# Conditioned LSTM with residual, then masked causal multi-head attention and projection

A Trainium2 kernel in raw Bass, and a series of changes to it. Each change is traced through the code, then its result is given.

The kernel first computes all gate inputs into `xp_dram`, then runs 1024 LSTM steps in phases of 128 positions; each phase has eight bodies of 16 steps. In phases 1 to 8, counted from 0, each body also starts one attention tile (four heads of one batch row) over the positions that earlier phases finished, with a softmax that subtracts its maximum. The tensor engine fills the gate banks `gp`, the score banks `S`, `PV` and the shared bank `misc`; the vector engine transposes gates, updates the cell and takes maxima; the scalar engine does Tanh, Exp and copies; sync and Pool stage operands. Hand-written semaphores order everything, with waits for counts computed from the step number, the tile number `T` and the position of each use of `misc`.

## The inputs

The reference program's inputs, by name, type and shape:

~~~text
x: float32 [2, 1024, 256]
cond_1024: float32 [2, 256]
mask_Bx1x1xS_ff0: float32 [2, 1, 1, 1024]
L0_cond_Wx: float32 [256, 1024]
L0_cond_Wh: float32 [256, 1024]
L0_cond_b: float32 [1024]
L1_cond_c_attn_w: float32 [256, 768]
L1_cond_c_attn_b: float32 [768]
L1_cond_c_proj_w: float32 [256, 256]
L1_cond_c_proj_b: float32 [256]
L1_cond_uk_w: float32 [256, 256]
L1_cond_uk_b: float32 [256]
L1_cond_uv_w: float32 [256, 256]
L1_cond_uv_b: float32 [256]
~~~

## The kernel

This version passes the check below.

~~~python
from contextlib import ExitStack
import concourse.bass as bass
from concourse import mybir
F32 = mybir.dt.float32
BF16 = mybir.dt.bfloat16
ALU = mybir.AluOpType
ACT = mybir.ActivationFunctionType
AX = mybir.AxisListType.X
P = 128
BATCH, SEQ, D = 2, 1024, 256
HEADS, HDIM = 16, 16
KT = D // P
QUADS = 4
LANES = 32
GATES = 4
HALF = GATES * LANES
STEPS = 16
BLOCK = P
PHASES = SEQ // BLOCK
BODIES = BLOCK // STEPS
TILES = HEADS // QUADS
ROWS = STEPS // 2 * BATCH
CHUNK = 4
XCH = P // BATCH
MASK_ROW, MAX_ROW = HDIM, HDIM + 1
NEG = -1e30
SCALE = HDIM ** -0.5
def lstm_attention(nc, x_t, wx, wh, b_x, h0, w_qk, b_qk, w_v, b_v, w_p, b_p, w_uk, b_uk, w_uv, b_uv,
                   mask, ident_in, sel_in, tri_in, tri_t_in, head_col, head_row, out):
    ctx = ExitStack()
    with ctx:
        def sb(name, shape, dt=F32):
            return ctx.enter_context(nc.sbuf_tensor(name, shape, dt))
        def bank(name):
            return ctx.enter_context(nc.psum_tensor(name, [P, 512], F32))
        def sem(name):
            return ctx.enter_context(nc.semaphore(name))
        xp_dram = nc.dram_tensor("gate_inputs", (SEQ * BATCH, GATES * D), F32, kind="Internal").ap()
        xT = sb("xT", [P, KT, SEQ, BATCH])
        Wx = sb("Wx", [P, KT, GATES * D])
        Wh = sb("Wh", [P, KT, GATES * D])
        bx = sb("bx", [P, GATES * D])
        condT = sb("condT", [P, KT, BATCH])
        cond4 = sb("cond4", [P, KT, BATCH, QUADS])
        Wqk = sb("Wqk", [P, TILES, 2, KT, P])
        Bqk = sb("Bqk", [2, TILES, 2, P])
        Wv = sb("Wv", [P, KT, TILES, P])
        Bv = sb("Bv", [1, TILES, P])
        Wp = sb("Wp", [P, TILES, D])
        bp = sb("bp", [P, D])
        Wuk = sb("Wuk", [P, KT, TILES, P])
        Buk = sb("Buk", [1, TILES, P])
        Wuv = sb("Wuv", [P, KT, TILES, P])
        Buv = sb("Buv", [1, TILES, P])
        ones_mask = sb("ones_mask", [2, BATCH, SEQ])
        ident = sb("ident", [P, P])
        identh = sb("identh", [P, P], BF16)
        sel = sb("sel", [P, P])
        tri = sb("tri", [P, P])
        tri_t = sb("tri_t", [P, P])
        tri_th = sb("tri_th", [P, P], BF16)
        headc = sb("headc", [P, QUADS])
        headr = sb("headr", [QUADS, P])
        xp_st = [sb(f"xp_st{i}", [P, GATES * D]) for i in range(2)]
        Tsb = [sb(f"gates_t{b}", [P, HALF]) for b in range(KT)]
        G = [sb(f"gates{b}", [P, 2, GATES * BATCH + BATCH]) for b in range(KT)]
        UV = [sb(f"uv{b}", [P, 2 * BATCH]) for b in range(KT)]
        TC = [sb(f"tanh_c{b}", [P, BATCH]) for b in range(KT)]
        ring = sb("h2_ring", [P, STEPS, KT, BATCH])
        X1 = [sb(f"x1_{i}", [P, KT, BATCH, BLOCK]) for i in range(2)]
        xps = sb("xps", [P, 2, 512])
        kv_all = sb("kv_all", [P, BODIES, SEQ + PHASES * P])
        KIMG = sb("KIMG", [P, BODIES, QUADS])
        kimg = sb("kimg", [P, BODIES])
        VIMG = sb("VIMG", [QUADS, BODIES, P])
        wst = sb("wst", [P, 2, KT, P])
        bst = sb("bst", [2, 2, P])
        x1st = sb("x1st", [P, KT, BLOCK])
        kst = sb("kst", [P, SEQ])
        vst = sb("vst", [P, PHASES, P])
        kimg_st = sb("kimg_st", [P, QUADS])
        vimg_st = sb("vimg_st", [QUADS, P])
        qT = sb("qT", [P, BLOCK])
        qaug = sb("qaug", [P, BLOCK])
        mx = sb("mx", [P, QUADS, 4])
        MT = sb("MT", [P, P])
        junk = sb("junk", [P, QUADS, P])
        PT = sb("PT", [P, QUADS, PHASES, BLOCK])
        PTi = sb("PTi", [QUADS, BLOCK])
        oT = sb("oT", [P, BLOCK])
        rec = sb("rec", [P, BLOCK])
        OT = sb("OT", [P, BLOCK])
        OUT = [sb(f"out_rows{i}", [P, BATCH, D]) for i in range(2)]
        gp = [bank(f"gates_ps{b}") for b in range(KT)]
        S = [bank(f"scores_ps{j}") for j in range(QUADS)]
        PV = bank("pv_ps")
        misc = bank("misc_ps")
        def sems(text):
            return [sem(name) for name in text.split()]
        loaded, ones_set, scaled, ready = sems("loaded ones_set weights_scaled prologue_done")
        xp_mm, xp_add, img_mm, img_copied, img_made = sems("xp_mm xp_add img_mm img_copied img_made")
        xp_out = [sem(f"xp_out{i}") for i in range(2)]
        xp_in = [sem(f"gate_inputs_in{i}") for i in range(2)]
        x1_evac, wst_in, x1st_in, kst_in, vst_in, k_stored, out_stored = sems(
            "x1_evac wst_in x1st_in kst_in vst_in k_stored out_stored")
        bst_ready, kimg_ready, vimg_ready, vimg_used = sems("bst_ready kimg_ready vimg_ready vimg_used")
        misc_ready, misc_free = sems("misc_ready misc_free")
        p1_ready, p2_ready, exp_done = [[sem(f"{name}_{c}") for c in range(2)]
                                        for name in ("scores_ready", "scores_t_ready", "exp_done")]
        max0_done, max_done, mt_done, pv_ready, oT_ready, OT_ready = sems(
            "max0_done max_done mt_done pv_ready oT_ready OT_ready")
        g_ready, t_done, th_done, uv_done, c_done, tc_done, h_done = [
            [sem(f"{name}{b}") for b in range(KT)]
            for name in ("g_ready", "t_done", "th_done", "uv_done", "c_done", "tc_done", "h_done")]
        block = ctx.enter_context(nc.Block())
        LOADS = [(xT, x_t), (Wx, wx), (Wh, wh), (condT, h0), (Wqk, w_qk), (Bqk, b_qk), (Wv, w_v),
                 (Bv, b_v), (Wp, w_p), (Wuk, w_uk), (Buk, b_uk), (Wuv, w_uv), (Buv, b_uv),
                 (ident, ident_in), (sel, sel_in), (tri, tri_in), (tri_t, tri_t_in),
                 (headc, head_col), (headr, head_row)]
        N_LOAD = 16 * (len(LOADS) + 3)
        XPN = 2 * SEQ // XCH
        def inner(n):
            return 0 if isinstance(n, int) else 1
        def tiles_before(ph, n):
            return BODIES * (ph - 1) + n
        def late_tiles_before(ph, n):
            return BODIES * (ph - 1 - CHUNK) + n
        def wait(eng, semaphore, count):
            if not (isinstance(count, int) and count <= 0):
                eng.wait_ge(semaphore, count)
        def misc_use(ph, n, new, old, name):
            first = not inner(n)
            names = (["q", "k", "img1", "v"] + ["init"] * first + ["max"]) * new + ["sel"] * old + ["img2"] * new + ["proj"] * old
            before = 8 * tiles_before(ph, n) + (ph - 1) + inner(n) - 2 * (not (ph == 1 and first))
            return before + names.index(name)
        def chunks(blocks):
            return [(c, min(CHUNK, blocks - c)) for c in range(0, blocks, CHUNK)]
        def wait_exps(eng, ph, n):
            if (ph if inner(n) else ph - 1) > CHUNK:
                eng.wait_ge(exp_done[1], late_tiles_before(ph, n))
            else:
                wait(eng, exp_done[0], tiles_before(ph, n))
        def bodies(eng, body):
            with eng.Fori(0, BODIES) as n:
                body(0, n, 1, 0, 0)
            for ph in range(1, PHASES + 1):
                body(ph, 0, int(ph < PHASES), 1, int(ph > 1))
                with eng.Fori(1, BODIES) as n:
                    body(ph, n, int(ph < PHASES), 1, 1)
            body(PHASES + 1, 0, 0, 0, 1)
        @block.sync
        def _(sp):
            for dst, source in LOADS:
                sp.dma_start(dst[:], source).then_inc(loaded, 16)
            sp.dma_start(bx[:, :], b_x.partition_broadcast(P)).then_inc(loaded, 16)
            sp.dma_start(bp[:, :], b_p.partition_broadcast(P)).then_inc(loaded, 16)
            sp.wait_ge(ones_set, 1)
            sp.dma_start(ones_mask[1:2, :, :], mask).then_inc(loaded, 16)
            for c in range(XPN):
                sp.wait_ge(xp_add, c + 1)
                sp.dma_start(xp_dram[c // 2 * P:(c // 2 + 1) * P, c % 2 * 512:(c % 2 + 1) * 512],
                             xps[:, c % 2, :]).then_inc(xp_out[c % 2], 16)
            for half in range(2):
                sp.wait_ge(xp_out[half], 16 * (XPN // 2))
            sp.wait_ge(ready, 1)
            for half in range(2):
                sp.dma_start(xp_st[half][0:ROWS, :], xp_dram[half * ROWS:(half + 1) * ROWS, :]).then_inc(xp_in[half], 16)
            sp.wait_ge(loaded, N_LOAD)
            sp.dma_start(wst[:], Wqk[:, 0]).then_inc(wst_in, 16)
            def body(ph, n, lstm, new, old):
                t = BLOCK * ph + STEPS * n
                T = tiles_before(ph, n)
                cur, B = (ph - 1) % 2, ph
                row = sp.snap((t + STEPS) % SEQ * BATCH) if lstm else None
                batch, next_tile = (sp.snap(n // TILES), sp.snap((n + 1) % TILES)) if inner(n) else (0, 1)
                if new:
                    sp.wait_ge(x1_evac, 2 * BODIES * ph)
                    sp.dma_start(x1st[:], X1[cur][:, :, batch, :]).then_inc(x1st_in, 16)
                    if B > 1:
                        if not inner(n):
                            sp.wait_ge(k_stored, 16 * T)
                        if (B if inner(n) else B - 1) > CHUNK:
                            sp.wait_ge(p2_ready[1], late_tiles_before(ph, n))
                        else:
                            sp.wait_ge(p2_ready[0], T)
                        sp.dma_start(kst[:, 0:(B - 1) * BLOCK], kv_all[:, n, 0:(B - 1) * BLOCK]).then_inc(kst_in, 16)
                    if B < PHASES:
                        sp.wait_ge(misc_free, misc_use(ph, n, new, old, "k") + 1)
                        sp.dma_start(kv_all[:, n, (B - 1) * BLOCK:B * BLOCK],
                                     kst[:, (B - 1) * BLOCK:B * BLOCK]).then_inc(k_stored, 16)
                    sp.wait_ge(misc_ready, misc_use(ph, n, new, old, "k") + 1)
                    sp.dma_start(wst[:], Wqk[:, next_tile]).then_inc(wst_in, 16)
                if lstm:
                    sp.wait_ge(g_ready[1], t + STEPS // 2)
                    sp.dma_start(xp_st[0][0:ROWS, :], xp_dram[bass.ds(row, ROWS), :]).then_inc(xp_in[0], 16)
                if new:
                    sp.wait_ge(misc_free, misc_use(ph, n, new, old, "v") + 1)
                    wait(sp, pv_ready, T)
                    sp.dma_start(vst[:, 0:B, :].rearrange("p k m -> p (k m)"),
                                 kv_all[:, n, SEQ:SEQ + B * P]).then_inc(vst_in, 16)
                if lstm:
                    sp.wait_ge(g_ready[1], t + STEPS)
                    sp.dma_start(xp_st[1][0:ROWS, :], xp_dram[bass.ds(row + ROWS, ROWS), :]).then_inc(xp_in[1], 16)
                if old and not inner(n):
                    i = ph - 2
                    sp.wait_ge(misc_free, misc_use(ph, n, new, old, "proj") + 1)
                    for b in range(BATCH):
                        sp.dma_start(out[b, i * BLOCK:(i + 1) * BLOCK, :], OUT[i % 2][:, b, :]).then_inc(out_stored, 16)
            bodies(sp, body)
            sp.wait_ge(out_stored, 16 * BATCH * PHASES)
            sp.wait_ge(wst_in, 16 * (BODIES * PHASES + 1))
        @block.gpsimd
        def _(pool):
            nc.gpsimd.memset(ones_mask[:], 1.0).then_inc(ones_set, 1)
            pool.wait_ge(loaded, N_LOAD)
            pool.wait_ge(img_made, 2)
            nc.gpsimd.tensor_copy(bst[:], Bqk[:, 0]).then_inc(bst_ready, 1)
            nc.gpsimd.tensor_copy(kimg_st[:], KIMG[:, 0]).then_inc(kimg_ready, 1)
            def body(ph, n, lstm, new, old):
                if not new:
                    return
                pool.wait_ge(misc_ready, misc_use(ph, n, new, old, "k") + 1)
                nc.gpsimd.tensor_copy(bst[:], Bqk[:, (n + 1) % TILES]).then_inc(bst_ready, 1)
                wait(pool, vimg_used, tiles_before(ph, n))
                nc.gpsimd.tensor_copy(vimg_st[:], VIMG[:, n]).then_inc(vimg_ready, 1)
                pool.wait_ge(misc_ready, misc_use(ph, n, new, old, "img2") + 1)
                nc.gpsimd.tensor_copy(kimg_st[:], KIMG[:, (n + 1) % BODIES]).then_inc(kimg_ready, 1)
            bodies(pool, body)
        @block.tensor
        def _(pe):
            mm = nc.tensor.matmul
            def group(b, lhsT, rhs, start, stop):
                for j in range(QUADS):
                    lo = j * D + b * HALF
                    last = mm(gp[b][LANES * j:LANES * j + BATCH, 0:HALF], lhsT, rhs[:, lo:lo + HALF],
                              start=start, stop=stop, skip_group_check=True, tile_position=(0, LANES * j))
                return last
            def inject(step):
                half, k = divmod(step, STEPS // 2)
                for b in range(KT):
                    group(b, ident[:, BATCH * k:BATCH * k + BATCH], xp_st[half], True, False)
            pe.wait_ge(scaled, 1)
            for c in range(XPN):
                if c >= QUADS:
                    pe.wait_ge(xp_add, c - QUADS + 1)
                for k in range(KT):
                    last = mm(S[c % QUADS][:, :],
                              xT[:, k, c // 2 * XCH:(c // 2 + 1) * XCH, :].rearrange("p t b -> p (t b)"),
                              Wx[:, k, c % 2 * 512:(c % 2 + 1) * 512], start=k == 0, stop=k == KT - 1)
                last.then_inc(xp_mm, 1)
            pe.wait_ge(ready, 1)
            for tile in range(TILES):
                o = misc[:, BATCH * tile:BATCH * tile + BATCH]
                for k in range(KT):
                    mm(o, Wuk[:, k, tile, :], condT[:, k, :], start=k == 0, stop=False, skip_group_check=True)
                last = mm(o, Buk[:, tile, :], ones_mask[0:1, 0, 0:BATCH], start=False, stop=True, skip_group_check=True)
            last.then_inc(img_mm, 1)
            pe.wait_ge(xp_add, XPN)
            for b in range(BATCH):
                for k in range(KT):
                    mm(S[b][0:QUADS, :], cond4[:, k, b, :], Wuv[:, k].rearrange("p t m -> p (t m)"), start=k == 0, stop=False)
                last = mm(S[b][0:QUADS, :], ones_mask[0:1, 0, 0:QUADS], Buv[:].rearrange("p t m -> p (t m)"), start=False, stop=True)
            last.then_inc(img_mm, 1)
            pe.wait_ge(img_made, 2)
            pe.wait_ge(xp_in[0], 16)
            inject(0)
            def body(ph, n, lstm, new, old):
                t = BLOCK * ph + STEPS * n
                T = tiles_before(ph, n)
                cur, B = (ph - 1) % 2, ph
                Bold = ph if inner(n) else ph - 1
                mask_at = (B - 1) * BLOCK
                def open_misc(name):
                    wait(pe, misc_free, misc_use(ph, n, new, old, name))
                def quad(j):
                    return slice(LANES * j, LANES * (j + 1))
                def scores_t(c, blocks, total):
                    for kb in blocks:
                        col = (kb - c) * BLOCK
                        for j in range(QUADS):
                            last = mm(S[j][:, col:col + BLOCK], kst[quad(j), kb * BLOCK:(kb + 1) * BLOCK],
                                      qaug[quad(j), :], start=True, stop=kb != total - 1,
                                      skip_group_check=True, tile_position=(LANES * j, 0))
                        if kb == total - 1:
                            for j in range(QUADS):
                                last = mm(S[j][:, col:col + BLOCK], identh[:, :], tri_th[:, :], start=False,
                                          stop=True, skip_group_check=True)
                    return last
                def values(blocks, total):
                    for kb in blocks:
                        for j in range(QUADS):
                            last = mm(PV[quad(j), 0:BLOCK], vst[:, kb, quad(j)], PT[:, j, kb, :],
                                      start=False, stop=kb == total - 1, skip_group_check=True,
                                      tile_position=(0, LANES * j))
                    return last
                for st in range(STEPS):
                    if lstm:
                        for k in range(KT):
                            pe.wait_ge(h_done[k], t + st + 1)
                            for b in range(KT):
                                last = group(b, ring[:, (st - 1) % STEPS, k, :], Wh[:, k], False, k == KT - 1)
                                if k == KT - 1:
                                    last.then_inc(g_ready[b], 1)
                    if st == 0 and old and Bold > CHUNK + 2:
                        scores_t(CHUNK, range(CHUNK + 2, Bold), Bold).then_inc(p2_ready[1], 1)
                    if st in (1, 2) and new:
                        open_misc("q" if st == 1 else "k")
                        if st == 1:
                            pe.wait_ge(wst_in, 16 * (T + 1))
                            pe.wait_ge(bst_ready, T + 1)
                            pe.wait_ge(x1_evac, 2 * BODIES * ph)
                        for k in range(KT):
                            mm(misc[:, 0:BLOCK], wst[:, st - 1, k, :], X1[cur][:, k, n // TILES, :], start=k == 0, stop=False)
                        mm(misc[:, 0:BLOCK], bst[:, st - 1, :], ones_mask[:, n // TILES, mask_at:mask_at + BLOCK],
                           start=False, stop=True).then_inc(misc_ready, 1)
                    if st == 3 and new:
                        open_misc("img1")
                        pe.wait_ge(kimg_ready, T + 1)
                        mm(misc[:, 0:QUADS], qT[:, :], kimg_st[:, :], start=True, stop=True).then_inc(misc_ready, 1)
                        if B > 1:
                            pe.wait_ge(kst_in, 16 * (T - BODIES + 1))
                        wait_exps(pe, ph, n)
                    if new and (st == 3 or (st == 7 and B > CHUNK)):
                        half = int(st == 7)
                        c, nb = chunks(B)[half]
                        if half:
                            pe.wait_ge(max0_done, late_tiles_before(ph, n) + 1)
                        for j in range(QUADS):
                            last = mm(S[j][:, 0:nb * BLOCK], qT[quad(j), :], kst[quad(j), c * BLOCK:(c + nb) * BLOCK],
                                      start=True, stop=True, tile_position=(LANES * j, 0))
                        last.then_inc(p1_ready[half], 1)
                    if st == 4 and new:
                        open_misc("v")
                        pe.wait_ge(x1st_in, 16 * (T + 1))
                        for k in range(KT):
                            mm(misc[:, 0:P], x1st[:, k, :], Wv[:, k, n % TILES, :], start=k == 0, stop=False)
                        mm(misc[:, 0:P], ones_mask[0:1, 0, 0:BLOCK], Bv[:, n % TILES, :], start=False,
                           stop=True).then_inc(misc_ready, 1)
                    if st == 5 and new and not inner(n):
                        open_misc("init")
                        for b in range(BATCH):
                            for k in range(KT):
                                lo = b * D + k * P
                                last = nc.tensor.transpose(misc[:, lo:lo + P], X1[cur][:, k, b, :], ident[:, :])
                        last.then_inc(misc_ready, 1)
                    if old and st in (5, 6, 8, 9):
                        lo = {5: 0, 6: 2, 8: 4, 9: 6}[st]
                        some = range(lo, min(lo + 2, Bold))
                        if st == 5:
                            pe.wait_ge(vimg_ready, T)
                            mm(PV[:, 0:BLOCK], vimg_st[:, :], PTi[:, :], start=True, stop=False,
                               skip_group_check=True).then_inc(vimg_used, 1)
                            pe.wait_ge(exp_done[0], T)
                            pe.wait_ge(vst_in, 16 * T)
                        if st == 8 and some:
                            pe.wait_ge(exp_done[1], late_tiles_before(ph, n))
                        if some:
                            last = values(some, Bold)
                            if some[-1] == Bold - 1:
                                last.then_inc(pv_ready, 1)
                    if st == 11 and new:
                        open_misc("max")
                        pe.wait_ge(mt_done, T + 1)
                        nc.tensor.transpose(misc[:, 0:P], MT[:, :], ident[:, :]).then_inc(misc_ready, 1)
                    if st == 12 and old:
                        open_misc("sel")
                        pe.wait_ge(oT_ready, T)
                        mm(misc[:, 0:BLOCK], sel[:, :], oT[:, :], start=True, stop=True).then_inc(misc_ready, 1)
                    if new and st in (12, 13):
                        if st == 12:
                            pe.wait_ge(misc_free, misc_use(ph, n, new, old, "max") + 1)
                        nb = min(CHUNK, B)
                        some = range(0, min(2, nb)) if st == 12 else range(2, nb)
                        if some:
                            last = scores_t(0, some, B)
                            if some[-1] == nb - 1:
                                last.then_inc(p2_ready[0], 1)
                    if st == 14 and new:
                        open_misc("img2")
                        mm(misc[0:QUADS, 0:BLOCK], kimg_st[:, :], qaug[:, :], start=True,
                           stop=True).then_inc(misc_ready, 1)
                    if new and st == 15 and B > CHUNK:
                        pe.wait_ge(exp_done[0], T + 1)
                        last = scores_t(CHUNK, range(CHUNK, min(CHUNK + 2, B)), B)
                        if B <= CHUNK + 2:
                            last.then_inc(p2_ready[1], 1)
                    if st == 15 and old:
                        open_misc("proj")
                        pe.wait_ge(OT_ready, T)
                        tile = (n - 1) % TILES if inner(n) else TILES - 1
                        mm(misc[:, 0:D], OT[:, :], Wp[:, tile, :], start=True, stop=True).then_inc(misc_ready, 1)
                    if lstm:
                        nxt = (st + 1) % STEPS
                        if nxt == 0:
                            pe.wait_ge(xp_in[0], 16 * (BODIES * ph + n + 2))
                        if nxt == STEPS // 2:
                            pe.wait_ge(xp_in[1], 16 * (BODIES * ph + n + 1))
                        for b in range(KT):
                            pe.wait_ge(t_done[b], t + st + 1)
                        inject(nxt)
            bodies(pe, body)
        @block.scalar
        def _(act):
            act.wait_ge(ready, 1)
            nc.scalar.activation(TC[0][:, :], condT[:, 0, :], ACT.Tanh)
            act.wait_ge(img_mm, 1)
            nc.scalar.activation(kimg[:, :].rearrange("p (b t) -> p t b", b=BATCH),
                                 misc[:, 0:BODIES].rearrange("p (t b) -> p t b", b=BATCH), ACT.Copy).then_inc(img_copied, 1)
            def body(ph, n, lstm, new, old):
                t = BLOCK * ph + STEPS * n
                T = tiles_before(ph, n)
                B = ph
                Bold = ph if inner(n) else ph - 1
                def exps(c, total, heads):
                    nb = min(CHUNK, total - c)
                    for j in heads:
                        last = nc.scalar.activation(PT[:, j, c:c + nb, :].rearrange("p k q -> p (k q)"),
                                                    S[j][:, 0:nb * BLOCK], ACT.Exp)
                    if heads[-1] == QUADS - 1:
                        last.then_inc(exp_done[c // CHUNK], 1)
                for st in range(STEPS):
                    now, nxt = st % 2, (st + 1) % 2
                    if lstm:
                        for b in range(KT):
                            act.wait_ge(t_done[b], t + st + 1)
                            nc.scalar.activation(
                                G[b][:, now, 0:GATES * BATCH].rearrange("p (g r) -> p g r", r=BATCH),
                                Tsb[b][:, :].rearrange("p (g r) -> p g r", g=GATES)[:, :, 0:BATCH],
                                ACT.Tanh).then_inc(th_done[b], 1)
                        for b in range(KT):
                            act.wait_ge(c_done[b], t + st + 1)
                            nc.scalar.activation(TC[b][:, :], G[b][:, nxt, GATES * BATCH:], ACT.Tanh,
                                                 scale=0.5).then_inc(tc_done[b], 1)
                    if st in (0, 1) and old and Bold > CHUNK:
                        if st == 0:
                            act.wait_ge(p2_ready[1], late_tiles_before(ph, n))
                        exps(CHUNK, Bold, (0, 1) if st == 0 else (2, 3))
                    if st == 1 and new:
                        act.wait_ge(misc_ready, misc_use(ph, n, new, old, "q") + 1)
                        nc.scalar.activation(qT[:, :], misc[:, 0:BLOCK], ACT.Copy, scale=SCALE).then_inc(misc_free, 1)
                    if st == 2 and new:
                        act.wait_ge(misc_ready, misc_use(ph, n, new, old, "k") + 1)
                        wait(act, k_stored, 16 * T if B < PHASES else 16 * BODIES * (PHASES - 1))
                        nc.scalar.activation(kst[:, (B - 1) * BLOCK:B * BLOCK], misc[:, 0:BLOCK],
                                             ACT.Copy).then_inc(misc_free, 1)
                    if st == 4 and new:
                        act.wait_ge(misc_ready, misc_use(ph, n, new, old, "v") + 1)
                        nc.scalar.activation(kv_all[:, n, SEQ + (B - 1) * P:SEQ + B * P], misc[:, 0:P], ACT.Copy).then_inc(misc_free, 1)
                    if st == 9 and old:
                        act.wait_ge(pv_ready, T)
                        nc.scalar.activation(oT[:, :], PV[:, 0:BLOCK], ACT.Copy).then_inc(oT_ready, 1)
                    if st in (13, 14) and new:
                        if st == 13:
                            act.wait_ge(p2_ready[0], T + 1)
                        exps(0, B, (0, 1) if st == 13 else (2, 3))
                    if st == 14 and new:
                        act.wait_ge(misc_ready, misc_use(ph, n, new, old, "img2") + 1)
                        nc.scalar.activation(PTi[:, :], misc[0:QUADS, 0:BLOCK], ACT.Exp).then_inc(misc_free, 1)
            bodies(act, body)
        @block.vector
        def _(dve):
            v = nc.vector
            dve.wait_ge(loaded, N_LOAD)
            for w, of_sigmoids, of_tanh in ((Wx, 0.5, None), (Wh, 0.25, 0.5)):
                gates = w[:].rearrange("p k (m g c) -> p (k m) g c", g=GATES, c=LANES)
                v.tensor_scalar(gates[:, :, 0:3, :], gates[:, :, 0:3, :], of_sigmoids, None, ALU.mult)
                if of_tanh:
                    v.tensor_scalar(gates[:, :, 3, :], gates[:, :, 3, :], of_tanh, None, ALU.mult)
            gates = bx[:, :].rearrange("p (m g c) -> p m g c", g=GATES, c=LANES)
            v.tensor_scalar(gates[:, :, 0:3, :], gates[:, :, 0:3, :], 0.5, None, ALU.mult).then_inc(scaled, 1)
            for b in range(KT):
                v.memset(xp_st[b][:, :], 0.0)
                v.memset(gp[b][:, :], 0.0)
                v.memset(G[b][:, 0, GATES * BATCH:], 0.0)
            v.memset(MT[:, :], 0.0)
            v.tensor_copy(identh[:, :], ident[:, :])
            v.tensor_copy(tri_th[:, :], tri_t[:, :])
            for r in range(QUADS):
                v.tensor_copy(cond4[:, :, :, r], condT[:, :, :])
            for k in range(KT):
                v.tensor_scalar(ring[:, STEPS - 1, k, :], condT[:, k, :], 2.0, None, ALU.mult).then_inc(h_done[k], 1)
            v.memset(UV[0][:, :], 0.0).then_inc(ready, 1)
            dve.wait_ge(scaled, 1)
            for c in range(XPN):
                dve.wait_ge(xp_mm, c + 1)
                if c >= 2:
                    dve.wait_ge(xp_out[c % 2], 16 * (c // 2))
                v.tensor_tensor(xps[:, c % 2, :], S[c % QUADS][:, :], bx[:, c % 2 * 512:(c % 2 + 1) * 512],
                                ALU.add).then_inc(xp_add, 1)
            dve.wait_ge(img_copied, 1)
            v.tensor_tensor(KIMG[:, :, :], kimg[:, :].unsqueeze(2).to_broadcast([P, BODIES, QUADS]),
                            headc[:, :].unsqueeze(1).to_broadcast([P, BODIES, QUADS]), ALU.mult).then_inc(img_made, 1)
            dve.wait_ge(img_mm, 2)
            for b in range(BATCH):
                last = v.tensor_tensor(VIMG[:, b * TILES:(b + 1) * TILES, :],
                                       S[b][0:QUADS, :].rearrange("p (t m) -> p t m", t=TILES),
                                       headr[:, :].unsqueeze(1).to_broadcast([QUADS, TILES, P]), ALU.mult)
            last.then_inc(img_made, 1)
            def body(ph, n, lstm, new, old):
                t = BLOCK * ph + STEPS * n
                T = tiles_before(ph, n)
                cur, B = (ph - 1) % 2, ph
                def maxima(c, j):
                    full = min(CHUNK, B - 1 - c)
                    if full > 0:
                        last = v.reduce_max(mx[:, j, 2 + c // CHUNK:3 + c // CHUNK], S[j][:, 0:full * BLOCK], AX)
                    if full < CHUNK:
                        last = v.tensor_tensor_reduce(out=junk[:, j, :], in0=S[j][:, full * BLOCK:(full + 1) * BLOCK],
                                                      in1=tri[:, :], scale=1.0, scalar=NEG, op0=ALU.add, op1=ALU.max,
                                                      accum_out=mx[:, j, 1:2])
                    return last
                for st in range(STEPS):
                    now, nxt = st % 2, (st + 1) % 2
                    if lstm:
                        for b in range(KT):
                            dve.wait_ge(g_ready[b], t + st + 1)
                            v.transpose(Tsb[b][:, :], gp[b][:, 0:HALF]).then_inc(t_done[b], 1)
                        for b in range(KT):
                            dve.wait_ge(th_done[b], t + st + 1)
                            v.scalar_tensor_tensor(UV[b][:, :], G[b][:, now, 0:4], 1.0, G[b][:, now, 6:10],
                                                   ALU.add, ALU.mult).then_inc(uv_done[b], 1)
                            dve.wait_ge(uv_done[b], t + st + 1)
                            v.scalar_tensor_tensor(G[b][:, nxt, 8:10], UV[b][:, 2:4], 0.5, UV[b][:, 0:2],
                                                   ALU.mult, ALU.add).then_inc(c_done[b], 1)
                        for b in range(KT):
                            dve.wait_ge(tc_done[b], t + st + 1)
                            v.scalar_tensor_tensor(ring[:, st, b, :], G[b][:, now, 4:6], 1.0, TC[b][:, :],
                                                   ALU.add, ALU.mult).then_inc(h_done[b], 1)
                    if st == 3 and new:
                        dve.wait_ge(p1_ready[0], T + 1)
                        dve.wait_ge(misc_ready, misc_use(ph, n, new, old, "img1") + 1)
                        v.tensor_copy(mx[:, :, 0], misc[:, 0:QUADS]).then_inc(misc_free, 1)
                    if st in (3, 4, 5, 6) and new:
                        last = maxima(0, st - 3)
                        if st == 6 and B > CHUNK:
                            last.then_inc(max0_done, 1)
                        elif st == 6:
                            last.then_inc(max_done, 1)
                    if st == 5 and new and not inner(n):
                        dve.wait_ge(misc_ready, misc_use(ph, n, new, old, "init") + 1)
                        wait(dve, out_stored, 16 * BATCH * (ph - 2))
                        v.tensor_tensor(OUT[cur][:, :, :], misc[:, :].rearrange("p (b f) -> p b f", b=BATCH),
                                        bp[:, :].unsqueeze(1).to_broadcast([P, BATCH, D]), ALU.add).then_inc(misc_free, 1)
                    if st == 7 and new and B > CHUNK:
                        dve.wait_ge(p1_ready[1], late_tiles_before(ph, n) + 1)
                    if lstm and st in (7, 15):
                        half = int(st == 15)
                        at = t + half * STEPS // 2
                        where = STEPS * n + half * STEPS // 2
                        for k in range(KT):
                            dve.wait_ge(h_done[k], at + STEPS // 2 + 1)
                        for b in range(BATCH):
                            last = v.scalar_tensor_tensor(
                                X1[ph % 2][:, :, b, bass.ds(where, STEPS // 2)],
                                ring[:, half * STEPS // 2:(half + 1) * STEPS // 2, :, b].rearrange("p t k -> p k t"), 0.5,
                                xT[:, :, bass.ds(at, STEPS // 2), b], ALU.mult, ALU.add)
                        last.then_inc(x1_evac, 1)
                    if st in (7, 8, 9, 10) and new and B > CHUNK:
                        last = maxima(CHUNK, st - 7)
                        if st == 10:
                            last.then_inc(max_done, 1)
                    if st == 10 and new:
                        dve.wait_ge(max_done, T + 1)
                        parts = 2 + (B > 1) + (B > CHUNK + 1)
                        v.tensor_reduce(MT[:, MAX_ROW::LANES], mx[:, :, 0:parts], AX, ALU.max,
                                        negate=True).then_inc(mt_done, 1)
                    if st == 11 and new:
                        dve.wait_ge(misc_ready, misc_use(ph, n, new, old, "max") + 1)
                        v.tensor_tensor(qaug[:, :], qT[:, :], misc[:, 0:BLOCK], ALU.add).then_inc(misc_free, 1)
                    if st == 12 and old:
                        dve.wait_ge(misc_ready, misc_use(ph, n, new, old, "sel") + 1)
                        v.reciprocal(rec[:, 0:BLOCK // 2], misc[:, 0:BLOCK // 2])
                    if st == 13 and old:
                        v.reciprocal(rec[:, BLOCK // 2:], misc[:, BLOCK // 2:BLOCK]).then_inc(misc_free, 1)
                    if st == 14 and old:
                        dve.wait_ge(misc_free, misc_use(ph, n, new, old, "sel") + 1)
                        v.tensor_tensor(OT[:, :], oT[:, :], rec[:, :], ALU.mult).then_inc(OT_ready, 1)
                    if st == 15 and old:
                        o = OUT[cur][:, (n - 1) // TILES, :] if inner(n) else OUT[1 - cur][:, BATCH - 1, :]
                        dve.wait_ge(misc_ready, misc_use(ph, n, new, old, "proj") + 1)
                        v.tensor_tensor(o, o, misc[:, 0:D], ALU.add).then_inc(misc_free, 1)
            bodies(dve, body)
def _positions():
    import numpy as np
    feature = np.array([[64 * (q // 32) + 32 * k + q % 32 for q in range(128)] for k in range(2)])
    column = np.array([256 * g + 64 * j + 32 * b + p for j in range(4) for b in range(2) for g in range(4) for p in range(32)])
    return feature, column
def kernel(**inputs):
    import numpy as np
    import concourse.bacc as _bacc
    from concourse import mybir as _mybir
    from concourse.bass_utils import run_bass_kernel_spmd as _run
    g = {k: np.asarray(v) for k, v in inputs.items()}
    feature, column = _positions()
    def by_feature(w):
        return w[feature].transpose(1, 0, *range(2, w.ndim + 1))
    def in_slots(w, ones=()):
        w = w.reshape(*w.shape[:-1], TILES, QUADS, HDIM)
        padded = np.zeros((*w.shape[:-1], LANES), np.float32)
        padded[..., :HDIM] = w
        for at, value in ones:
            padded[..., at] = value
        return padded.reshape(*w.shape[:-3], TILES, P)
    c_w, c_b = g["L1_cond_c_attn_w"], g["L1_cond_c_attn_b"]
    w_qk = np.stack([in_slots(by_feature(c_w[:, i * D:(i + 1) * D])) for i in range(2)], 1)
    b_q = in_slots(c_b[0:D], [(MASK_ROW, 1 / SCALE)])
    b_k = in_slots(c_b[D:2 * D], [(MAX_ROW, 1.0)])
    mask_slot = in_slots(np.zeros(D, np.float32), [(MASK_ROW, 1.0)])
    b_qk = np.stack([np.stack([b_q, b_k], 1), np.stack([np.zeros_like(b_q), mask_slot], 1)])
    rows = in_slots(np.ascontiguousarray(g["L1_cond_c_proj_w"].T)).transpose(2, 1, 0)
    block = np.arange(P) // LANES
    arrays = {
        "x_t": by_feature(g["x"].transpose(2, 1, 0)),
        "wx": by_feature(g["L0_cond_Wx"][:, column]),
        "wh": by_feature(g["L0_cond_Wh"][:, column]),
        "b_x": g["L0_cond_b"][column],
        "h0": by_feature(g["cond_1024"].T),
        "w_qk": w_qk.transpose(0, 3, 1, 2, 4),
        "b_qk": b_qk,
        "w_v": in_slots(by_feature(c_w[:, 2 * D:])),
        "b_v": in_slots(c_b[2 * D:], [(HDIM, 1.0)])[None],
        "w_p": rows[:, :, feature.reshape(-1)],
        "b_p": g["L1_cond_c_proj_b"][feature.reshape(-1)],
        "w_uk": in_slots(by_feature(g["L1_cond_uk_w"].T)),
        "b_uk": in_slots(g["L1_cond_uk_b"], [(MAX_ROW, 1.0)])[None],
        "w_uv": in_slots(by_feature(g["L1_cond_uv_w"].T)),
        "b_uv": in_slots(g["L1_cond_uv_b"], [(HDIM, 1.0)])[None],
        "mask": g["mask_Bx1x1xS_ff0"].reshape(1, BATCH, SEQ),
        "ident_in": np.eye(P, dtype=np.float32),
        "sel_in": ((np.arange(P)[:, None] % LANES == HDIM) & (block[:, None] == block)).astype(np.float32),
        "tri_in": np.where(np.arange(P)[None] > np.arange(P)[:, None], np.float32(NEG), np.float32(0)),
        "tri_t_in": np.where(np.arange(P)[:, None] > np.arange(P)[None], np.float32(NEG), np.float32(0)),
        "head_col": (block[:, None] == np.arange(QUADS)).astype(np.float32),
        "head_row": (np.arange(QUADS)[:, None] == block).astype(np.float32),
    }
    arrays = {k: np.ascontiguousarray(v) for k, v in arrays.items()}
    nc = _bacc.Bacc("TRN2", target_bir_lowering=False, num_devices=1)
    args = {k: nc.dram_tensor(k, v.shape, _mybir.dt.float32, kind="ExternalInput").ap() for k, v in arrays.items()}
    out = nc.dram_tensor("out", (BATCH, SEQ, D), _mybir.dt.float32, kind="ExternalOutput").ap()
    lstm_attention(nc, **args, out=out)
    r = _run(nc, [arrays], core_ids=[0])
    rows = r.results[0]["out"]
    return rows.reshape(BATCH, SEQ, KT, QUADS, LANES).transpose(0, 1, 3, 2, 4).reshape(BATCH, SEQ, D)
~~~

## The check

Each version is built for the chip and then run in the instruction-level simulator with its race detector on. The run must end, and the outputs must be finite and agree with the reference within bounds. A version can fail by a data race (a PSUM bank conflict among them), a semaphore race, a deadlock, NaN or inf, wrong values, a read of memory that it has not written, or a refusal by the build. The simulator fills memory that was never written with NaN and refuses most reads of bytes that still belong to an earlier tile.

## Change 1, to the kernel above

~~~diff
--- before.py
+++ after.py
@@ -69,7 +69,8 @@
         ring = sb("h2_ring", [P, STEPS, KT, BATCH])
         X1 = [sb(f"x1_{i}", [P, KT, BATCH, BLOCK]) for i in range(2)]
         xps = sb("xps", [P, 2, 512])
-        kv_all = sb("kv_all", [P, BODIES, SEQ + PHASES * P])
+        kT_all = sb("kT_all", [P, BODIES, SEQ])
+        V_all = sb("V_all", [P, BODIES, PHASES, P])
         KIMG = sb("KIMG", [P, BODIES, QUADS])
         kimg = sb("kimg", [P, BODIES])
         VIMG = sb("VIMG", [QUADS, BODIES, P])
@@ -183,10 +184,10 @@
                             sp.wait_ge(p2_ready[1], late_tiles_before(ph, n))
                         else:
                             sp.wait_ge(p2_ready[0], T)
-                        sp.dma_start(kst[:, 0:(B - 1) * BLOCK], kv_all[:, n, 0:(B - 1) * BLOCK]).then_inc(kst_in, 16)
+                        sp.dma_start(kst[:, 0:(B - 1) * BLOCK], kT_all[:, n, 0:(B - 1) * BLOCK]).then_inc(kst_in, 16)
                     if B < PHASES:
                         sp.wait_ge(misc_free, misc_use(ph, n, new, old, "k") + 1)
-                        sp.dma_start(kv_all[:, n, (B - 1) * BLOCK:B * BLOCK],
+                        sp.dma_start(kT_all[:, n, (B - 1) * BLOCK:B * BLOCK],
                                      kst[:, (B - 1) * BLOCK:B * BLOCK]).then_inc(k_stored, 16)
                     sp.wait_ge(misc_ready, misc_use(ph, n, new, old, "k") + 1)
                     sp.dma_start(wst[:], Wqk[:, next_tile]).then_inc(wst_in, 16)
@@ -194,10 +195,9 @@
                     sp.wait_ge(g_ready[1], t + STEPS // 2)
                     sp.dma_start(xp_st[0][0:ROWS, :], xp_dram[bass.ds(row, ROWS), :]).then_inc(xp_in[0], 16)
                 if new:
+                    wait(sp, pv_ready, T)
                     sp.wait_ge(misc_free, misc_use(ph, n, new, old, "v") + 1)
-                    wait(sp, pv_ready, T)
-                    sp.dma_start(vst[:, 0:B, :].rearrange("p k m -> p (k m)"),
-                                 kv_all[:, n, SEQ:SEQ + B * P]).then_inc(vst_in, 16)
+                    sp.dma_start(vst[:, 0:B, :], V_all[:, n, 0:B, :]).then_inc(vst_in, 16)
                 if lstm:
                     sp.wait_ge(g_ready[1], t + STEPS)
                     sp.dma_start(xp_st[1][0:ROWS, :], xp_dram[bass.ds(row + ROWS, ROWS), :]).then_inc(xp_in[1], 16)
@@ -445,7 +445,7 @@
                                              ACT.Copy).then_inc(misc_free, 1)
                     if st == 4 and new:
                         act.wait_ge(misc_ready, misc_use(ph, n, new, old, "v") + 1)
-                        nc.scalar.activation(kv_all[:, n, SEQ + (B - 1) * P:SEQ + B * P], misc[:, 0:P], ACT.Copy).then_inc(misc_free, 1)
+                        nc.scalar.activation(V_all[:, n, B - 1, :], misc[:, 0:P], ACT.Copy).then_inc(misc_free, 1)
                     if st == 9 and old:
                         act.wait_ge(pv_ready, T)
                         nc.scalar.activation(oT[:, :], PV[:, 0:BLOCK], ACT.Copy).then_inc(oT_ready, 1)
@@ -527,9 +527,9 @@
                             v.scalar_tensor_tensor(ring[:, st, b, :], G[b][:, now, 4:6], 1.0, TC[b][:, :],
                                                    ALU.add, ALU.mult).then_inc(h_done[b], 1)
                     if st == 3 and new:
-                        dve.wait_ge(p1_ready[0], T + 1)
                         dve.wait_ge(misc_ready, misc_use(ph, n, new, old, "img1") + 1)
                         v.tensor_copy(mx[:, :, 0], misc[:, 0:QUADS]).then_inc(misc_free, 1)
+                        dve.wait_ge(p1_ready[0], T + 1)
                     if st in (3, 4, 5, 6) and new:
                         last = maxima(0, st - 3)
                         if st == 6 and B > CHUNK:
@@ -541,21 +541,9 @@
                         wait(dve, out_stored, 16 * BATCH * (ph - 2))
                         v.tensor_tensor(OUT[cur][:, :, :], misc[:, :].rearrange("p (b f) -> p b f", b=BATCH),
                                         bp[:, :].unsqueeze(1).to_broadcast([P, BATCH, D]), ALU.add).then_inc(misc_free, 1)
-                    if st == 7 and new and B > CHUNK:
-                        dve.wait_ge(p1_ready[1], late_tiles_before(ph, n) + 1)
-                    if lstm and st in (7, 15):
-                        half = int(st == 15)
-                        at = t + half * STEPS // 2
-                        where = STEPS * n + half * STEPS // 2
-                        for k in range(KT):
-                            dve.wait_ge(h_done[k], at + STEPS // 2 + 1)
-                        for b in range(BATCH):
-                            last = v.scalar_tensor_tensor(
-                                X1[ph % 2][:, :, b, bass.ds(where, STEPS // 2)],
-                                ring[:, half * STEPS // 2:(half + 1) * STEPS // 2, :, b].rearrange("p t k -> p k t"), 0.5,
-                                xT[:, :, bass.ds(at, STEPS // 2), b], ALU.mult, ALU.add)
-                        last.then_inc(x1_evac, 1)
                     if st in (7, 8, 9, 10) and new and B > CHUNK:
+                        if st == 7:
+                            dve.wait_ge(p1_ready[1], late_tiles_before(ph, n) + 1)
                         last = maxima(CHUNK, st - 7)
                         if st == 10:
                             last.then_inc(max_done, 1)
@@ -579,6 +567,18 @@
                         o = OUT[cur][:, (n - 1) // TILES, :] if inner(n) else OUT[1 - cur][:, BATCH - 1, :]
                         dve.wait_ge(misc_ready, misc_use(ph, n, new, old, "proj") + 1)
                         v.tensor_tensor(o, o, misc[:, 0:D], ALU.add).then_inc(misc_free, 1)
+                    if lstm and st in (11, 15):
+                        half = int(st == 15)
+                        at = t + half * STEPS // 2
+                        where = STEPS * n + half * STEPS // 2
+                        for k in range(KT):
+                            dve.wait_ge(h_done[k], at + STEPS // 2 + 1)
+                        for b in range(BATCH):
+                            last = v.scalar_tensor_tensor(
+                                X1[ph % 2][:, :, b, bass.ds(where, STEPS // 2)],
+                                ring[:, half * STEPS // 2:(half + 1) * STEPS // 2, :, b].rearrange("p t k -> p k t"), 0.5,
+                                xT[:, :, bass.ds(at, STEPS // 2), b], ALU.mult, ALU.add)
+                        last.then_inc(x1_evac, 1)
             bodies(dve, body)
 def _positions():
     import numpy as np
~~~

The change splits kv_all into kT_all and V_all, reorders the waits on pv_ready and p1_ready, and moves the first-half X1 write from step 7 to step 11. Two things are to be checked: whether ring slots 0 to 7 still hold that half's states when X1 is written at step 11, and whether misc and mx are safely ordered with the img1 copy ahead of the p1_ready wait.

The vector engine writes `ring[:, st, b, :]` at step `st` of every body that runs the LSTM, so slot 0 is next overwritten at step 0 of the following such body, if there is one. `h_done` starts at 1, and step 7 raises it to t + 9, which is what `at + STEPS // 2 + 1` asks for with `at` equal to t. At step 11 slots 0 to 7 therefore hold this body's states. Each such body still raises `x1_evac` twice, so 16 * ph is reached as phase ph - 1 ends.

At step 3 the tensor engine issues the img1 matmul before the score matmuls that raise `p1_ready[0]`. The copy waits for that matmul's `misc_ready`, and `open_misc("v")` counts its release, three for the first tile. It writes `mx[:, :, 0]`, whereas `maxima` writes columns 1 to 3 and still follows the `p1_ready` wait. The previous tile's reduce of `mx` raised `mt_done` before the "max" transpose that step 11 awaited. Both buffers stay ordered.

The `vst` load still passes both of its waits, and `V_all[:, n, B - 1, :]` is written before the awaited `misc_free` count.

Verdict: it passes the check.

Result: the version passed the check.

## Change 2, to the kernel above

~~~diff
--- before.py
+++ after.py
@@ -24,6 +24,7 @@
 XCH = P // BATCH
 MASK_ROW, MAX_ROW = HDIM, HDIM + 1
 NEG = -1e30
+ONES_AT, C_AT = GATES, 7
 SCALE = HDIM ** -0.5
 def lstm_attention(nc, x_t, wx, wh, b_x, h0, w_qk, b_qk, w_v, b_v, w_p, b_p, w_uk, b_uk, w_uv, b_uv,
                    mask, ident_in, sel_in, tri_in, tri_t_in, head_col, head_row, out):
@@ -63,8 +64,8 @@
         headr = sb("headr", [QUADS, P])
         xp_st = [sb(f"xp_st{i}", [P, GATES * D]) for i in range(2)]
         Tsb = [sb(f"gates_t{b}", [P, HALF]) for b in range(KT)]
-        G = [sb(f"gates{b}", [P, 2, GATES * BATCH + BATCH]) for b in range(KT)]
-        UV = [sb(f"uv{b}", [P, 2 * BATCH]) for b in range(KT)]
+        G = [sb(f"gates{b}", [P, 2, BATCH, 8]) for b in range(KT)]
+        products = [sb(f"products{b}", [P, BATCH, 4]) for b in range(KT)]
         TC = [sb(f"tanh_c{b}", [P, BATCH]) for b in range(KT)]
         ring = sb("h2_ring", [P, STEPS, KT, BATCH])
         X1 = [sb(f"x1_{i}", [P, KT, BATCH, BLOCK]) for i in range(2)]
@@ -424,13 +425,12 @@
                         for b in range(KT):
                             act.wait_ge(t_done[b], t + st + 1)
                             nc.scalar.activation(
-                                G[b][:, now, 0:GATES * BATCH].rearrange("p (g r) -> p g r", r=BATCH),
+                                G[b][:, now, :, 0:GATES].rearrange("p r g -> p g r"),
                                 Tsb[b][:, :].rearrange("p (g r) -> p g r", g=GATES)[:, :, 0:BATCH],
                                 ACT.Tanh).then_inc(th_done[b], 1)
                         for b in range(KT):
                             act.wait_ge(c_done[b], t + st + 1)
-                            nc.scalar.activation(TC[b][:, :], G[b][:, nxt, GATES * BATCH:], ACT.Tanh,
-                                                 scale=0.5).then_inc(tc_done[b], 1)
+                            nc.scalar.activation(TC[b][:, :], G[b][:, nxt, :, C_AT], ACT.Tanh).then_inc(tc_done[b], 1)
                     if st in (0, 1) and old and Bold > CHUNK:
                         if st == 0:
                             act.wait_ge(p2_ready[1], late_tiles_before(ph, n))
@@ -471,7 +471,8 @@
             for b in range(KT):
                 v.memset(xp_st[b][:, :], 0.0)
                 v.memset(gp[b][:, :], 0.0)
-                v.memset(G[b][:, 0, GATES * BATCH:], 0.0)
+                v.memset(G[b][:, :, :, ONES_AT:ONES_AT + 2], 1.0)
+                v.memset(G[b][:, 0, :, C_AT:C_AT + 1], 0.0)
             v.memset(MT[:, :], 0.0)
             v.tensor_copy(identh[:, :], ident[:, :])
             v.tensor_copy(tri_th[:, :], tri_t[:, :])
@@ -479,7 +480,7 @@
                 v.tensor_copy(cond4[:, :, :, r], condT[:, :, :])
             for k in range(KT):
                 v.tensor_scalar(ring[:, STEPS - 1, k, :], condT[:, k, :], 2.0, None, ALU.mult).then_inc(h_done[k], 1)
-            v.memset(UV[0][:, :], 0.0).then_inc(ready, 1)
+            v.memset(products[0][:, :, :], 0.0).then_inc(ready, 1)
             dve.wait_ge(scaled, 1)
             for c in range(XPN):
                 dve.wait_ge(xp_mm, c + 1)
@@ -517,14 +518,17 @@
                             v.transpose(Tsb[b][:, :], gp[b][:, 0:HALF]).then_inc(t_done[b], 1)
                         for b in range(KT):
                             dve.wait_ge(th_done[b], t + st + 1)
-                            v.scalar_tensor_tensor(UV[b][:, :], G[b][:, now, 0:4], 1.0, G[b][:, now, 6:10],
-                                                   ALU.add, ALU.mult).then_inc(uv_done[b], 1)
-                            dve.wait_ge(uv_done[b], t + st + 1)
-                            v.scalar_tensor_tensor(G[b][:, nxt, 8:10], UV[b][:, 2:4], 0.5, UV[b][:, 0:2],
-                                                   ALU.mult, ALU.add).then_inc(c_done[b], 1)
+                            for r in range(BATCH):
+                                last = v.tensor_tensor_reduce(
+                                    out=products[b][:, r, :].rearrange("p (a k) -> p a k", a=2),
+                                    in0=G[b][:, now, r, :].rearrange("p (a k) -> p a k", a=2)[:, :, 0:2],
+                                    in1=G[b][:, now, r, GATES - 1:C_AT + 1:C_AT - GATES + 1].unsqueeze(1).to_broadcast([P, 2, 2]),
+                                    scale=0.5, scalar=0.0, op0=ALU.mult, op1=ALU.add,
+                                    accum_out=G[b][:, nxt, r, C_AT:C_AT + 1])
+                            last.then_inc(c_done[b], 1)
                         for b in range(KT):
                             dve.wait_ge(tc_done[b], t + st + 1)
-                            v.scalar_tensor_tensor(ring[:, st, b, :], G[b][:, now, 4:6], 1.0, TC[b][:, :],
+                            v.scalar_tensor_tensor(ring[:, st, b, :], G[b][:, now, :, 2], 1.0, TC[b][:, :],
                                                    ALU.add, ALU.mult).then_inc(h_done[b], 1)
                     if st == 3 and new:
                         dve.wait_ge(p1_ready[0], T + 1)
~~~

The change lays G out per batch row with columns of ones and computes the cell state by one tensor_tensor_reduce per row, replacing UV. Two things are to be checked: whether the halved sum over the paired columns equals the cell state that the unscaled Tanh expects, and whether c_done, raised by the second reduce alone, covers both accum_out writes before the scalar engine reads G.

Columns 0 to 3 of a row of G hold gates g0 to g3, columns 4 and 5 hold the memset ones, and column 7 holds the cell c. `in0` keeps two of each four columns: g0, g1, 1, 1. `in1` steps 3:8:4 and repeats: g3, c, g3, c. With `scale=0.5` the sum is 0.5(g0 + 1)g3 + 0.5(g1 + 1)c. The old update kept C = 2c as (g0 + 1)g3 + 0.5(g1 + 1)C and halved it inside Tanh, so the unscaled Tanh now gets the same argument. In a row of G the scalar engine writes only columns `0:GATES`, which leaves the ones intact.

Per half, the reduces go out for r = 0 and r = 1, and `last` raises `c_done` once per step, matching t + st + 1. The second reads row 1 of `now`, which the first does not write. The Trainium skill (TensorE and VectorE pages) gives VectorE a strict FIFO queue and one chain of eight slices, so the second's results leave behind the first's. The vector engine's own next read of column 7 stands behind `tc_done`. Both accumulators are covered.

Verdict: it passes the check.

Result: the version passed the check.

## Change 3, on top of change 1

~~~diff
--- before.py
+++ after.py
@@ -172,6 +172,8 @@
                 t = BLOCK * ph + STEPS * n
                 T = tiles_before(ph, n)
                 cur, B = (ph - 1) % 2, ph
+                if new:
+                    v_written, v_used = sp.snap(misc_use(ph, n, new, old, "v") + 1), sp.snap(T)
                 row = sp.snap((t + STEPS) % SEQ * BATCH) if lstm else None
                 batch, next_tile = (sp.snap(n // TILES), sp.snap((n + 1) % TILES)) if inner(n) else (0, 1)
                 if new:
@@ -195,8 +197,8 @@
                     sp.wait_ge(g_ready[1], t + STEPS // 2)
                     sp.dma_start(xp_st[0][0:ROWS, :], xp_dram[bass.ds(row, ROWS), :]).then_inc(xp_in[0], 16)
                 if new:
-                    wait(sp, pv_ready, T)
-                    sp.wait_ge(misc_free, misc_use(ph, n, new, old, "v") + 1)
+                    wait(sp, pv_ready, v_used)
+                    sp.wait_ge(misc_free, v_written)
                     sp.dma_start(vst[:, 0:B, :], V_all[:, n, 0:B, :]).then_inc(vst_in, 16)
                 if lstm:
                     sp.wait_ge(g_ready[1], t + STEPS)
@@ -527,9 +529,9 @@
                             v.scalar_tensor_tensor(ring[:, st, b, :], G[b][:, now, 4:6], 1.0, TC[b][:, :],
                                                    ALU.add, ALU.mult).then_inc(h_done[b], 1)
                     if st == 3 and new:
+                        dve.wait_ge(p1_ready[0], T + 1)
                         dve.wait_ge(misc_ready, misc_use(ph, n, new, old, "img1") + 1)
                         v.tensor_copy(mx[:, :, 0], misc[:, 0:QUADS]).then_inc(misc_free, 1)
-                        dve.wait_ge(p1_ready[0], T + 1)
                     if st in (3, 4, 5, 6) and new:
                         last = maxima(0, st - 3)
                         if st == 6 and B > CHUNK:
@@ -544,6 +546,7 @@
                     if st in (7, 8, 9, 10) and new and B > CHUNK:
                         if st == 7:
                             dve.wait_ge(p1_ready[1], late_tiles_before(ph, n) + 1)
+                            dve.wait_ge(loaded, N_LOAD)
                         last = maxima(CHUNK, st - 7)
                         if st == 10:
                             last.then_inc(max_done, 1)
~~~

The change snaps the sync engine's counts for the vst load early in the body, moves the p1_ready wait ahead of the img1 copy, and adds a wait on loaded at step 7. Two things are to be checked: whether v_written and v_used hold the current tile's counts at their waits, and whether p1_ready can reach T + 1 before the img1 copy raises misc_free.

`T` depends on `ph` and `n`, and `misc_use` also on `new`, `old` and the name, which are Python constants where the snap is taken; `n` changes only when the `Fori` starts its next trip. Both snaps sit inside `body` under `if new`, the condition that also guards the two waits, so every trip takes them afresh. For phase 1, n = 3: the first body uses `misc` 7 times and the next two 8 each, 23 in all; "v" is the fourth use of this one, so `v_written` is 27 and `v_used` is 3. These are the counts that the waits need.

At step 3 the tensor engine issues the img1 matmul, passes `kst_in` and `wait_exps`, and issues the score matmuls whose last raises `p1_ready[0]`. Those matmuls write the `S` banks. The release of img1 is first asked for by `open_misc("v")` at step 4, so `p1_ready[0]` reaches T + 1 while img1 still sits in `misc`, and the copy then proceeds.

The wait on `loaded` asks for 16 * 22 = 352, a count that the vector engine already awaited at its start, so it is met on arrival.

Verdict: it passes the check.

Result: the version passed the check.

## Change 4, on top of change 1

~~~diff
--- before.py
+++ after.py
@@ -61,7 +61,7 @@
         tri_th = sb("tri_th", [P, P], BF16)
         headc = sb("headc", [P, QUADS])
         headr = sb("headr", [QUADS, P])
-        xp_st = [sb(f"xp_st{i}", [P, GATES * D]) for i in range(2)]
+        xp_st = [sb(f"xp_st{i}", [ROWS, GATES * D]) for i in range(2)]
         Tsb = [sb(f"gates_t{b}", [P, HALF]) for b in range(KT)]
         G = [sb(f"gates{b}", [P, 2, GATES * BATCH + BATCH]) for b in range(KT)]
         UV = [sb(f"uv{b}", [P, 2 * BATCH]) for b in range(KT)]
@@ -85,7 +85,7 @@
         qaug = sb("qaug", [P, BLOCK])
         mx = sb("mx", [P, QUADS, 4])
         MT = sb("MT", [P, P])
-        junk = sb("junk", [P, QUADS, P])
+        junk = sb("junk", [P, P])
         PT = sb("PT", [P, QUADS, PHASES, BLOCK])
         PTi = sb("PTi", [QUADS, BLOCK])
         oT = sb("oT", [P, BLOCK])
@@ -163,20 +163,18 @@
                              xps[:, c % 2, :]).then_inc(xp_out[c % 2], 16)
             for half in range(2):
                 sp.wait_ge(xp_out[half], 16 * (XPN // 2))
-            sp.wait_ge(ready, 1)
             for half in range(2):
-                sp.dma_start(xp_st[half][0:ROWS, :], xp_dram[half * ROWS:(half + 1) * ROWS, :]).then_inc(xp_in[half], 16)
+                sp.dma_start(xp_st[half][:, :], xp_dram[half * ROWS:(half + 1) * ROWS, :]).then_inc(xp_in[half], 16)
             sp.wait_ge(loaded, N_LOAD)
             sp.dma_start(wst[:], Wqk[:, 0]).then_inc(wst_in, 16)
             def body(ph, n, lstm, new, old):
                 t = BLOCK * ph + STEPS * n
                 T = tiles_before(ph, n)
                 cur, B = (ph - 1) % 2, ph
-                row = sp.snap((t + STEPS) % SEQ * BATCH) if lstm else None
-                batch, next_tile = (sp.snap(n // TILES), sp.snap((n + 1) % TILES)) if inner(n) else (0, 1)
+                row = (t + STEPS) % SEQ * BATCH if lstm else None
                 if new:
                     sp.wait_ge(x1_evac, 2 * BODIES * ph)
-                    sp.dma_start(x1st[:], X1[cur][:, :, batch, :]).then_inc(x1st_in, 16)
+                    sp.dma_start(x1st[:], X1[cur][:, :, n // TILES, :]).then_inc(x1st_in, 16)
                     if B > 1:
                         if not inner(n):
                             sp.wait_ge(k_stored, 16 * T)
@@ -190,17 +188,17 @@
                         sp.dma_start(kT_all[:, n, (B - 1) * BLOCK:B * BLOCK],
                                      kst[:, (B - 1) * BLOCK:B * BLOCK]).then_inc(k_stored, 16)
                     sp.wait_ge(misc_ready, misc_use(ph, n, new, old, "k") + 1)
-                    sp.dma_start(wst[:], Wqk[:, next_tile]).then_inc(wst_in, 16)
+                    sp.dma_start(wst[:], Wqk[:, (n + 1) % TILES]).then_inc(wst_in, 16)
                 if lstm:
                     sp.wait_ge(g_ready[1], t + STEPS // 2)
-                    sp.dma_start(xp_st[0][0:ROWS, :], xp_dram[bass.ds(row, ROWS), :]).then_inc(xp_in[0], 16)
+                    sp.dma_start(xp_st[0][:, :], xp_dram[bass.ds(row, ROWS), :]).then_inc(xp_in[0], 16)
                 if new:
                     wait(sp, pv_ready, T)
                     sp.wait_ge(misc_free, misc_use(ph, n, new, old, "v") + 1)
                     sp.dma_start(vst[:, 0:B, :], V_all[:, n, 0:B, :]).then_inc(vst_in, 16)
                 if lstm:
                     sp.wait_ge(g_ready[1], t + STEPS)
-                    sp.dma_start(xp_st[1][0:ROWS, :], xp_dram[bass.ds(row + ROWS, ROWS), :]).then_inc(xp_in[1], 16)
+                    sp.dma_start(xp_st[1][:, :], xp_dram[bass.ds(row + ROWS, ROWS), :]).then_inc(xp_in[1], 16)
                 if old and not inner(n):
                     i = ph - 2
                     sp.wait_ge(misc_free, misc_use(ph, n, new, old, "proj") + 1)
@@ -238,7 +236,7 @@
             def inject(step):
                 half, k = divmod(step, STEPS // 2)
                 for b in range(KT):
-                    group(b, ident[:, BATCH * k:BATCH * k + BATCH], xp_st[half], True, False)
+                    group(b, ident[0:ROWS, BATCH * k:BATCH * k + BATCH], xp_st[half], True, False)
             pe.wait_ge(scaled, 1)
             for c in range(XPN):
                 if c >= QUADS:
@@ -324,7 +322,7 @@
                         half = int(st == 7)
                         c, nb = chunks(B)[half]
                         if half:
-                            pe.wait_ge(max0_done, late_tiles_before(ph, n) + 1)
+                            pe.wait_ge(max0_done, T + 1)
                         for j in range(QUADS):
                             last = mm(S[j][:, 0:nb * BLOCK], qT[quad(j), :], kst[quad(j), c * BLOCK:(c + nb) * BLOCK],
                                       start=True, stop=True, tile_position=(LANES * j, 0))
@@ -469,7 +467,6 @@
             gates = bx[:, :].rearrange("p (m g c) -> p m g c", g=GATES, c=LANES)
             v.tensor_scalar(gates[:, :, 0:3, :], gates[:, :, 0:3, :], 0.5, None, ALU.mult).then_inc(scaled, 1)
             for b in range(KT):
-                v.memset(xp_st[b][:, :], 0.0)
                 v.memset(gp[b][:, :], 0.0)
                 v.memset(G[b][:, 0, GATES * BATCH:], 0.0)
             v.memset(MT[:, :], 0.0)
@@ -505,7 +502,7 @@
                     if full > 0:
                         last = v.reduce_max(mx[:, j, 2 + c // CHUNK:3 + c // CHUNK], S[j][:, 0:full * BLOCK], AX)
                     if full < CHUNK:
-                        last = v.tensor_tensor_reduce(out=junk[:, j, :], in0=S[j][:, full * BLOCK:(full + 1) * BLOCK],
+                        last = v.tensor_tensor_reduce(out=junk[:, :], in0=S[j][:, full * BLOCK:(full + 1) * BLOCK],
                                                       in1=tri[:, :], scale=1.0, scalar=NEG, op0=ALU.add, op1=ALU.max,
                                                       accum_out=mx[:, j, 1:2])
                     return last
~~~

The change shrinks xp_st to ROWS partitions and junk to one slice, drops the xp_st memset, the sync engine's ready wait and its snaps, and makes the max0_done wait use T + 1. Two things are to be checked: whether inject reads only xp_st rows that a completed DMA has written, and whether max0_done reaches T + 1 at every tile where the tensor engine waits for it.

`ROWS` is 16. Each `xp_st[half]` is now [16, 1024], every DMA into it fills all 16 rows, and `ident[0:ROWS, ...]` makes inject contract over those 16 alone. `inject(0)` follows `xp_in[0]` at 16, and the later ones follow counts made of the prologue load plus one reload per body. The rows read are written; with the memset gone, the dropped `ready` wait has no write to guard in `xp_st`.

The vector engine raises `max0_done` only where `st == 6 and B > CHUNK`. The 32 tiles of phases 1 to 4 raise `max_done` there instead. At the first tile of phase 5, T is 8 * 4 = 32; step 6 brings `max0_done` to 1, and the tensor engine's step 7 asks for T + 1 = 33.

The vector engine's step 7 waits for `p1_ready[1]` to reach 1. Those score matmuls stand behind the tensor engine's wait, and the next `max0_done` increment stands behind the vector engine's. Even phases 5 to 8 together hold only 32 increments. The circle is closed, and the scalar engine stalls for the next `t_done`.

Verdict: it deadlocks.

Result: the version deadlocked.

~~~text
DeadlockException: Deadlock detected!
simulate(): machine quiescent with 46 timeline(s) still parked — deadlock:
  core 0 I-1146: parked on SemWait { wait: SyncWait { sync_type: semaphore, id: 124, ant_name: Some("misc_ready"), wait_mode: sem_ge_imm, wait_value: Some(266), wait_reg: None }, receive_overhead_ns: 35 }
  core 0 I-1148: parked on DeviceAcquire { device: Engine { engine: Pool, component: WAIT_STAGE }, role: OTHER, parts: DeviceParts { mask: 65535, mode: 0 } }
  core 0 I-12271: parked on SemWait { wait: SyncWait { sync_type: semaphore, id: 140, ant_name: Some("t_done0"), wait_mode: sem_ge_imm, wait_value: Some(649), wait_reg: None }, receive_overhead_ns: 8 }
  core 0 I-12273: parked on DeviceAcquire { device: Engine { engine: Activation, component: WAIT_STAGE }, role: OTHER, parts: DeviceParts { mask: 65535, mode: 0 } }
[cut]
~~~

## Change 5, to the kernel above

~~~diff
--- before.py
+++ after.py
@@ -469,7 +469,6 @@
             gates = bx[:, :].rearrange("p (m g c) -> p m g c", g=GATES, c=LANES)
             v.tensor_scalar(gates[:, :, 0:3, :], gates[:, :, 0:3, :], 0.5, None, ALU.mult).then_inc(scaled, 1)
             for b in range(KT):
-                v.memset(xp_st[b][:, :], 0.0)
                 v.memset(gp[b][:, :], 0.0)
                 v.memset(G[b][:, 0, GATES * BATCH:], 0.0)
             v.memset(MT[:, :], 0.0)
~~~

The change removes the memset that zeroes both xp_st buffers in the vector engine's prologue and leaves their shape, loads and readers as they were. Two things are to be checked: whether every xp_st partition that the matmuls of inject read has been written before they run, and whether the xp_st rows from ROWS up contribute exactly zero to gp.

`xp_st` keeps its shape [P, GATES * D], and its loads write `xp_st[half][0:ROWS, :]` with `ROWS` equal to 16. The memset was the writer of partitions 16 to 127. The tensor engine's `inject(0)` passes `ident[:, BATCH * k:BATCH * k + BATCH]` and the whole of `xp_st[half]` to `group`, where `rhs[:, lo:lo + HALF]` spans all 128 partitions. For j = 0, b = 0, `lo` is 0, so the first matmul reads columns 0 to 127 of `xp_st[0]`. Its wait on `xp_in[0]` for 16 shows only that the 16 loaded rows have landed. The other 112 partitions were never written, and this read is refused.

The columns of `ident` used here run from 0 to 15, and their rows 16 to 127 are zero. Against the memset's zeros the products were zero. By the check, unwritten memory holds NaN, and zero times NaN is NaN, which the sum over 128 partitions would carry into `gp`. In IEEE arithmetic, finite leftovers would multiply to zero, but a NaN or inf pattern would not. The refused read comes first, at the operand.

Verdict: it reads memory that it has not written, or goes out of bounds.

Result: the version read memory that it had not written, or went out of bounds.

~~~text
RuntimeError: Attempt to read data for sbuf tensor xp_st0 (id: 31) accessed memory that's partially uninitialized
~~~
